# Pairwise bilinear embedding interactions followed by a three-layer MLP

A Trainium2 kernel in raw Bass, and a series of changes to it. Each change is traced through the code, then its result is given.

The batch of 2048 runs as four chunks of 512, and in each chunk 20 tiles of two embedding fields are gathered by gpsimd into `rows` (four tiles of chunk 0 are looked up by one-hot matmuls instead) and transposed by PE into PSUM, from where the scalar engine copies them into `e_t`. Each chunk then walks 200 items, 136 units and 64 wides: PE multiplies by pair weights into a seven-bank PSUM ring, and the vector engine multiplies the result with the partner embedding. Unit products are summed over partitions by `sum_group`; wide products are reduced into `z_b` by the scalar or vector engine and turned by `turn_half`. The scalar engine copies both into ten `z_t` slots, from which the MLP of the previous chunk runs as seven steps spread over the items of the next. Every order between engines is a counted semaphore, with wait values computed from the tables `T_NUMBER`, `Z_NUMBER`, `BANKS` and `PLACE`.

## The inputs

The reference program's inputs, by name, type and shape:

~~~text
dense_ctx: float32 [2048, 16]
ids: int32 [2048, 40]
tbl_0: float32 [125000, 64]
tbl_1: float32 [125000, 64]
tbl_2: float32 [125000, 64]
tbl_3: float32 [1000, 64]
tbl_4: float32 [1000, 64]
tbl_5: float32 [1250, 64]
tbl_6: float32 [1250, 64]
tbl_7: float32 [12500, 64]
tbl_8: float32 [1250, 64]
tbl_9: float32 [12500, 64]
tbl_10: float32 [1250, 64]
tbl_11: float32 [1250, 64]
tbl_12: float32 [1250, 64]
tbl_13: float32 [1250, 64]
tbl_14: float32 [1000, 64]
tbl_15: float32 [1000, 64]
tbl_16: float32 [12500, 64]
tbl_17: float32 [12500, 64]
tbl_18: float32 [12500, 64]
tbl_19: float32 [1000, 64]
tbl_20: float32 [1250, 64]
tbl_21: float32 [1250, 64]
tbl_22: float32 [12500, 64]
tbl_23: float32 [1250, 64]
tbl_24: float32 [1250, 64]
tbl_25: float32 [1000, 64]
tbl_26: float32 [12500, 64]
tbl_27: float32 [1250, 64]
tbl_28: float32 [1250, 64]
tbl_29: float32 [1000, 64]
tbl_30: float32 [1000, 64]
tbl_31: float32 [1000, 64]
tbl_32: float32 [1000, 64]
tbl_33: float32 [1000, 64]
tbl_34: float32 [1250, 64]
tbl_35: float32 [1250, 64]
tbl_36: float32 [1000, 64]
tbl_37: float32 [1000, 64]
tbl_38: float32 [1250, 64]
tbl_39: float32 [1000, 64]
W_top1: float32 [796, 512]
b_top1: float32 [512]
W_top2: float32 [512, 256]
b_top2: float32 [256]
W_top3: float32 [256, 1]
L0_rec_param: float32 [64, 780, 64]
~~~

## The kernel

This version passes the check below.

~~~python
from contextlib import ExitStack
import concourse.bass as bass
from concourse import mybir
F32 = mybir.dt.float32
I32 = mybir.dt.int32
ALU = mybir.AluOpType
ACT = mybir.ActivationFunctionType
AX = mybir.AxisListType
P = 128
E = 64
FIELDS = 40
BATCH = 2048
DENSE = 16
H1, H2 = 512, 256
TILES = FIELDS // 2
NB = 512
CHUNKS = BATCH // NB
BT = NB // P
FIXED = 4
UNITS = [(m, k) for m in range(TILES) for k in range(FIXED if m >= FIXED else 0, m + m % 2)]
NU = len(UNITS)
BLOCKS = [(u, jj) for u, (m, k) in enumerate(UNITS) for jj in ((0, 1) if k < m else (0,))]
NBLK = len(BLOCKS)
BLOCKS_OF = [[b for b, (v, _) in enumerate(BLOCKS) if v == u] for u in range(NU)]
WIDES = [(m, t) for m in range(FIXED, TILES) for t in range(BT)]
NW = len(WIDES)
WIDE_PAIRS = 4 * FIXED
ALL_TILES = CHUNKS * TILES
IDX = FIELDS * BT
PIECE = 12
W_SLOTS = 3
G_SLOTS = 6
RING = 7
PROD_SLOTS = 12
WIDE_SLOTS = 4
REDUCE_LAG = 4
COLS = 4
SUMS = 2 * COLS
GROUPS = -(-NBLK // SUMS)
GROUP_FIRST = [min(SUMS * g, NBLK) for g in range(GROUPS + 1)]
Z_FIRST = [0, 7, 13, 19, 25, GROUPS]
ZS = len(Z_FIRST) - 1
HALVES = WIDE_PAIRS * (TILES - FIXED) // P
ZT = ZS + HALVES
Z_SLOTS = ZT + 3
DENSE_TILE = 3
DENSE_AT = (24, 56)
DENSE_PART = 8
ONE_HOT = (4, 5, 6, 7)
SMALL = (3, 4, 14, 15, 19, 25, 29, 30)
OTHERS = [f for f in range(FIELDS) if f not in SMALL]
FIELD_AT = OTHERS[:2 * ONE_HOT[0]] + list(SMALL) + OTHERS[2 * ONE_HOT[0]:]
HOT_P, HOT_J, HOT_SPLIT = 125, 8, 112
HOT_AT = {0: (4, 5, 6), 2: (7,)}
FIRST_TILES = [4, 5, 6, 7, 0, 1, 2, 3]
KH1, KH2 = H1 // P, H2 // P
STEPS = KH1 + KH2 + 1
TILE_AT = [-23, -14, -14, -1, -1, 8, 8, 8, 20, 20, 29, 37, 56, 66, 75, 75, 112, 112, 150, 171]
STEP_AT = [33, 50, 90, 103, 126, 137, 165]
TURN_LAG = 14
GROUP_LAG = [8, 7, 6, 5, 7, 5, 3, 6, 5, 5, 5, 6, 6, 6, 5, 5, 4, 4, 4, 5, 4, 5, 4, 5, 4, 5, 5, 5, 4, 4, 4, 3, 5]
BEHIND_LAST = 8
def pair(i, j):
    return i * FIELDS - i * (i + 1) // 2 + j - i - 1
def order(c):
    units = [("unit", u) for u in range(NU)]
    wides = [("wide", v) for v in range(NW)]
    head = sum(m < FIXED for m, _ in UNITS)
    if c > 0:
        items = units[:head]
        spread = NU - head - BEHIND_LAST
        for v in range(NW - 1):
            items += [wides[v]] + units[head + spread * v // (NW - 1):head + spread * (v + 1) // (NW - 1)]
        return items + [wides[-1]] + units[head + spread:]
    hot = [item for item in units if UNITS[item[1]][0] in ONE_HOT]
    items = hot + units[:head]
    for m in range(FIXED, TILES):
        row = [item for item in units if UNITS[item[1]][0] == m and item not in hot]
        for t in range(BT):
            items += [wides[(m - FIXED) * BT + t]] + row[len(row) * t // BT:len(row) * (t + 1) // BT]
    return items
ORDERS = [order(c) for c in range(CHUNKS)]
ITEMS = [(c, kind, i) for c in range(CHUNKS) for kind, i in ORDERS[c]]
NI = NU + NW
ALL_ITEMS = len(ITEMS)
PLACE = {item: n for n, item in enumerate(ITEMS)}
def row_of(item):
    _, kind, i = item
    return UNITS[i][0] if kind == "unit" else WIDES[i][0]
FIRST_OF = {}
for _n, _item in enumerate(ITEMS):
    FIRST_OF.setdefault((_item[0], row_of(_item)), _n)
def weight_plan():
    columns, place, pieces, at = [], {}, [], {}
    for c in range(CHUNKS):
        first = True
        for kind, i in ORDERS[c]:
            if kind == "wide" and WIDES[i][1] > 0:
                place[c, kind, i] = place[c, kind, i - 1]
                pieces[place[c, kind, i][0]][2] = PLACE[c, kind, i]
                continue
            size = 1 if kind == "unit" else FIXED
            if first or pieces[-1][1] + size > PIECE:
                if first and c > 1:
                    start = NU + FIXED * (TILES - FIXED)
                else:
                    start = len(columns)
                if not first and c > 1:
                    start = pieces[-1][0] + pieces[-1][1]
                pieces.append([start, 0, 0])
                first = False
            piece = pieces[-1]
            place[c, kind, i] = len(pieces) - 1, piece[1]
            if c < 2:
                m = row_of((c, kind, i))
                columns += [(m, UNITS[i][1])] if kind == "unit" else [(m, k) for k in range(FIXED)]
            piece[1] += size
            piece[2] = max(piece[2], PLACE[c, kind, i])
    return columns, place, pieces
COLUMNS, WEIGHT_PLACE, PIECES = weight_plan()
MLP_BEHIND = 2 * W_SLOTS
IDX_BEHIND = {c: 2 + W_SLOTS + min(WEIGHT_PLACE[c - 1, kind, i][0] for kind, i in ORDERS[c - 1]) for c in range(2, CHUNKS)}
def through(n):
    return 2 * (n + 1)
def unit_place(c, u):
    first = [v for v in range(NU) if UNITS[v][0] in ONE_HOT] if c == 0 else []
    return first.index(u) if u in first else u + sum(v > u for v in first)
UNIT_ORDER = [sorted(range(NU), key=lambda u: unit_place(c, u)) for c in range(CHUNKS)]
UNIT_PLACE = [[UNIT_ORDER[c].index(u) for u in range(NU)] for c in range(CHUNKS)]
BLOCK_ORDER = [[b for u in UNIT_ORDER[c] for b in BLOCKS_OF[u]] for c in range(CHUNKS)]
def z_tile_of(g):
    return max(t for t in range(ZS) if Z_FIRST[t] <= g)
def group_of(b):
    return max(g for g in range(GROUPS) if GROUP_FIRST[g] <= b)
def z_row(b):
    t = z_tile_of(group_of(b))
    v = b - GROUP_FIRST[Z_FIRST[t]]
    return t, 32 * (v % COLS) + 2 * (v // COLS)
def pairs_of(b):
    u, jj = BLOCKS[b]
    m, k = UNITS[u]
    if k < m:
        return [(2 * k + f, 2 * m + jj) for f in range(2)]
    return [(2 * m - 2, 2 * m - 1), (2 * m, 2 * m + 1)]
def prep_at(tile):
    c, m = divmod(tile, TILES)
    if c == 0:
        first = FIRST_OF[0, 5 if m == 4 else max(m, 1)]
        return first if m <= ONE_HOT[-1] else first - m
    return c * NI + TILE_AT[m]
def group_at(group):
    c, g = divmod(group, GROUPS)
    return last_of_group(group) + GROUP_LAG[g]
def last_of_group(group):
    c, g = divmod(group, GROUPS)
    return PLACE[c, "unit", BLOCKS[BLOCK_ORDER[c][GROUP_FIRST[g + 1] - 1]][0]]
def groups_with(c, place):
    return c * GROUPS + group_of(BLOCK_ORDER[c].index(BLOCKS_OF[UNIT_ORDER[c][place]][-1])) + 1
def turn_at(half):
    c, h = divmod(half, HALVES)
    return PLACE[c, "wide", NW // HALVES * (h + 1) - 1] + TURN_LAG
def reduced_by_vector(c, v):
    m, t = WIDES[v]
    return c == 0 and (t == 3 and m < 12 or t == 1 and m < 8)
def fixed_slot(c):
    return c % 2 * FIXED
def slot_of(tile):
    c, m = divmod(tile, TILES)
    if m < FIXED:
        return fixed_slot(c) + m, c // 2 + 1
    n = c * (TILES - FIXED) + m - FIXED - len(ONE_HOT)
    return 2 * FIXED + n % G_SLOTS, n // G_SLOTS + 1
def last_reader(c, m):
    return max(PLACE[c, kind, i] for kind, i in ORDERS[c]
               if (m in UNITS[i] or UNITS[i] == (m + 1, m + 1) if kind == "unit" else m == WIDES[i][0]))
TILE_ORDER = FIRST_TILES + list(range(len(FIRST_TILES), ALL_TILES))
T_NUMBER = {tile: n for n, tile in enumerate(TILE_ORDER)}
GATHERED = [tile for tile in range(ALL_TILES) if tile not in ONE_HOT]
TILES_AT = {}
for _t in TILE_ORDER:
    TILES_AT.setdefault(prep_at(_t), []).append(_t)
STEPS_AT = {(_c + 1) * NI + STEP_AT[_s]: (_c, _s) for _c in range(CHUNKS - 1) for _s in range(STEPS)}
HALVES_ALL = CHUNKS * HALVES
TURNS_AT = {turn_at(_h): _h for _h in range(HALVES_ALL)}
Z_ORDER = [item for _, item in sorted(
    [(group_at(c * GROUPS + Z_FIRST[t + 1] - 1) + 0.5, (c, t)) for c in range(CHUNKS) for t in range(ZS)]
    + [(turn_at(h), (h // HALVES, ZS + h % HALVES)) for h in range(HALVES_ALL)])]
Z_NUMBER = {item: n for n, item in enumerate(Z_ORDER)}
def z_all(c):
    return max(Z_NUMBER[c, t] for t in range(ZT)) + 1
def bank_plan():
    takers = []
    for n in range(ALL_ITEMS):
        takers += [("tile", t) for t in TILES_AT.get(n, ())]
        if n in STEPS_AT:
            c, s = STEPS_AT[n]
            takers.append(("step", c * STEPS + s))
        if n in TURNS_AT:
            takers.append(("turn", TURNS_AT[n]))
        takers += [("item", n)] * 2
    takers.append(("step", (CHUNKS - 1) * STEPS))
    takers += [("turn", h) for h in range(HALVES_ALL) if turn_at(h) >= ALL_ITEMS]
    takers += [("step", (CHUNKS - 1) * STEPS + s) for s in range(1, STEPS)]
    banks, before, owner = {}, {}, [None] * RING
    for i, taker in enumerate(takers):
        banks.setdefault(taker, []).append(i % RING)
        before.setdefault(taker, []).append(owner[i % RING])
        owner[i % RING] = taker
    return banks, before
BANKS, BEFORE = bank_plan()
def tiles_of(item):
    c, kind, i = item
    if kind == "wide":
        return [*range(FIXED), WIDES[i][0]]
    m, k = UNITS[i]
    return [m, k] if k < m else [m, m - 1]
def tile_waits():
    waits, most = {}, 0
    for n, item in enumerate(ITEMS):
        need = max(T_NUMBER[item[0] * TILES + m] for m in tiles_of(item)) + 1
        if need > most:
            waits[n] = most = need
    return waits
TILE_WAITS = tile_waits()
def bilinear_tower(nc, tables, idx, hot_ids, dense_t, weights, w1z, b1c, w2p, b2c, w3c, out):
    with ExitStack() as ctx:
        def sb(name, shape, dt=F32):
            return ctx.enter_context(nc.sbuf_tensor(name, shape, dt))
        def ps(name, shape):
            return ctx.enter_context(nc.psum_tensor(name, shape, F32))
        def sem(name):
            return ctx.enter_context(nc.semaphore(name))
        idx_now = sb("idx_now", [P, 2, IDX], I32)
        rows = sb("rows", [P, 2 * FIXED + G_SLOTS, BT, 2 * E])
        e_t = sb("e_t", [P, TILES, NB])
        w = sb("w", [P, W_SLOTS, PIECE * P])
        prod = sb("prod", [P, PROD_SLOTS, 2, NB])
        wide_prod = sb("wide_prod", [P, WIDE_SLOTS, 2, NB])
        z_b = sb("z_b", [P, HALVES, BT, P])
        z_t = sb("z_t", [P, Z_SLOTS, NB])
        w1 = sb("w1", [P, ZT * H1])
        w2 = sb("w2", [P, KH1, H2])
        w3 = sb("w3", [P, KH2])
        b1 = sb("b1", [P, KH1])
        b2 = sb("b2", [P, KH2])
        h1 = sb("h1", [P, KH1, NB])
        h2 = sb("h2", [P, KH2, NB])
        ident = sb("ident", [P, P])
        strip = sb("strip", [P, 62])
        first_row = sb("first_row", [P, 1], I32)
        first_row_f = sb("first_row_f", [P, 1])
        y = h1[0:1, 0, :]
        hot_table = [z_t[0:HOT_P, q, :] for q in range(len(SMALL))]
        hot_idx = [(h1[:, q, :] if q < KH1 else h2[:, q - KH1, :] if q < KH1 + KH2
                    else z_t[:, q + len(SMALL) - KH1 - KH2, :]).bitcast(I32) for q in range(len(SMALL))]
        hot = [wide_prod[0:HOT_P, q // 2, q % 2, :] for q in range(2 * WIDE_SLOTS)]
        ring = ps("ring", [P, RING, NB])
        z_ps = ps("z_ps", [P, NB])
        consts = sem("consts")
        strip_written = sem("strip_written")
        idx_in = sem("idx_in")
        mlp_in = sem("mlp_in")
        gathered = [sem(f"gathered{i}") for i in range(2 * FIXED + G_SLOTS)]
        w_in = [sem(f"w_in{i}") for i in range(W_SLOTS)]
        dense_in = sem("dense_in")
        hot_in = [sem(f"hot_in{i}") for i in range(len(ONE_HOT))]
        hot_ready = sem("hot_ready")
        hot_used = sem("hot_used")
        rows_known = sem("rows_known")
        transposed = sem("transposed")
        e_ready = sem("e_ready")
        t_ready = sem("t_ready")
        t_free = sem("t_free")
        summed = sem("summed")
        reduced_s = sem("reduced_s")
        reduced_v = sem("reduced_v")
        turned = sem("turned")
        z_copied = sem("z_copied")
        step_ps = sem("step_ps")
        step_done = sem("step_done")
        y_out = sem("y_out")
        block = ctx.enter_context(nc.Block())
        def wait_reduced(engine, wides):
            by_vector = sum(reduced_by_vector(*divmod(v, NW)) for v in range(wides))
            if by_vector:
                engine.wait_ge(reduced_v, by_vector)
            if wides > by_vector:
                engine.wait_ge(reduced_s, wides - by_vector)
        @block.sync
        def _(sp):
            def load(piece):
                slot = piece % W_SLOTS
                start, n, _ = PIECES[piece]
                sp.dma_start(w[:, slot, :n * P], weights[:, start * P:(start + n) * P]).then_inc(w_in[slot], 16)
            def load_idx(c):
                sp.dma_start(idx_now[:, c % 2, :], idx[:, c * IDX:c * IDX + IDX]).then_inc(idx_in, 16)
            def load_tables(i):
                for h in range(2):
                    table = tables[2 * ONE_HOT[i] + h].rearrange("(p j) e -> p (j e)", j=HOT_J)
                    for part in (slice(0, HOT_SPLIT), slice(HOT_SPLIT, HOT_P)):
                        sp.dma_start(z_t[part, 2 * i + h, :], table[part, :]).then_inc(hot_in[i], 16)
            load_idx(0)
            for i in range(2):
                load_tables(i)
            load(0)
            for i in range(2, len(ONE_HOT)):
                load_tables(i)
            sp.wait_ge(transposed, T_NUMBER[0] + 1)
            load_idx(1)
            for piece in range(1, W_SLOTS):
                load(piece)
            for piece in range(W_SLOTS, len(PIECES)):
                sp.wait_ge(t_ready, through(PIECES[piece - W_SLOTS][2]))
                load(piece)
                if piece == MLP_BEHIND:
                    for dst, src in ((b1[:, :], b1c), (b2[:, :], b2c), (w3[:, :], w3c), (w2[:, :, :], w2p),
                                     (w1[:, :], w1z)):
                        sp.dma_start(dst, src).then_inc(mlp_in, 16)
                for c in range(2, CHUNKS):
                    if piece == IDX_BEHIND[c]:
                        sp.wait_ge(transposed, (c - 1) * TILES)
                        load_idx(c)
        @block.gpsimd
        def _(pool):
            nc.gpsimd.memset(ident[:, :], 0.0).then_inc(consts, 1)
            pool.wait_ge(consts, 1)
            nc.gpsimd.affine_select(out=ident[:, :], in_=ident[:, :], compare_op=ALU.not_equal, fill=1.0,
                                    base=0, pattern=[[-1, P]], channel_multiplier=1).then_inc(consts, 1)
            nc.gpsimd.iota(first_row[:, :], [[1, 1]], base=0, channel_multiplier=HOT_J).then_inc(rows_known, 1)
            pool.wait_ge(idx_in, 16)
            for tile in GATHERED:
                c, m = divmod(tile, TILES)
                slot, use = slot_of(tile)
                if c > 0 and m == 0:
                    pool.wait_ge(idx_in, 16 * (c + 1))
                if m < FIXED and use > 1:
                    pool.wait_ge(t_free, through(PLACE[c - 2, "wide", NW - 1]))
                elif use > 1:
                    last = max(t for t in GATHERED if t < tile and slot_of(t)[0] == slot)
                    pool.wait_ge(transposed, T_NUMBER[last] + 1)
                for f in range(2):
                    for t in range(BT):
                        col = (m * 2 + f) * BT + t
                        nc.gpsimd.indirect_dma_start(
                            out=rows[:, slot, t, E * f:E * f + E], out_offset=None, in_=tables[m * 2 + f],
                            in_offset=bass.IndirectOffsetOnAxis(ap=idx_now[:, c % 2, col:col + 1], axis=0),
                        ).then_inc(gathered[slot], 16)
                    if c > 0 or m > 0 or f > 0:
                        pool.wait_ge(gathered[slot], 16 * BT * (f + 1 + 2 * (use - 1)))
        @block.scalar
        def _(act):
            for i in range(len(ONE_HOT)):
                for h in range(2):
                    q = 2 * i + h
                    act.dma_start(hot_idx[q], hot_ids[q:q + 1, :].broadcast_to([P, NB])).then_inc(hot_in[i], 16)
            def prepare(tile):
                c, m = divmod(tile, TILES)
                act.wait_ge(transposed, T_NUMBER[tile] + 1)
                if c > 0:
                    act.wait_ge(t_free, through(last_reader(c - 1, m)))
                nc.scalar.activation(e_t[:, m, :], ring[:, BANKS["tile", tile][0], :], ACT.Copy).then_inc(e_ready, 1)
            def z_slot(c, t):
                number = Z_NUMBER[c, t]
                if number >= Z_SLOTS:
                    act.wait_ge(step_ps, Z_ORDER[number - Z_SLOTS][0] * STEPS + KH1)
                return number % Z_SLOTS
            def copy_z(c, t):
                slot = z_slot(c, t)
                act.wait_ge(summed, c * GROUPS + Z_FIRST[t + 1])
                nc.scalar.activation(z_t[:, slot, :], z_ps[:, :], ACT.Copy).then_inc(z_copied, 1)
                if t == DENSE_TILE:
                    act.wait_ge(z_copied, Z_NUMBER[c, t] + 1)
                    for part, row in enumerate(DENSE_AT):
                        act.dma_start(z_t[row:row + DENSE_PART, slot, :],
                                      dense_t[DENSE_PART * part:DENSE_PART * part + DENSE_PART,
                                              c * NB:c * NB + NB]).then_inc(dense_in, 16)
            def copy_half(half):
                c, h = divmod(half, HALVES)
                slot = z_slot(c, ZS + h)
                act.wait_ge(turned, half + 1)
                nc.scalar.activation(z_t[:, slot, :], ring[:, BANKS["turn", half][0], :],
                                     ACT.Copy).then_inc(z_copied, 1)
            def reduce(c, v):
                m, t = WIDES[v]
                h, first = divmod((m - FIXED) * WIDE_PAIRS, P)
                slot = (c * NW + v) % WIDE_SLOTS
                if v % (NW // HALVES) == 0 and c > 0:
                    act.wait_ge(turned, (c - 1) * HALVES + h + 1)
                act.wait_ge(t_free, through(PLACE[c, "wide", v]))
                for jj in range(2):
                    for i in range(2 * FIXED):
                        products = wide_prod[:, slot, jj, E * i:E * i + E]
                        col = first + 2 * FIXED * jj + i
                        last = nc.scalar.activation(products, products, ACT.Copy, accum_out=z_b[:, h, t, col:col + 1])
                last.then_inc(reduced_s, 1)
            def finish_step(c, s):
                src = ring[:, BANKS["step", c * STEPS + s][0], :]
                act.wait_ge(step_ps, c * STEPS + s + 1)
                if s < KH1:
                    if s == 0 and c > 0:
                        act.wait_ge(y_out, 16 * c)
                    nc.scalar.activation(h1[:, s, :], src, ACT.Relu, bias=b1[:, s:s + 1]).then_inc(step_done, 1)
                elif s < KH1 + KH2:
                    h = s - KH1
                    nc.scalar.activation(h2[:, h, :], src, ACT.Relu, bias=b2[:, h:h + 1]).then_inc(step_done, 1)
                else:
                    nc.scalar.activation(y, src[0:1, :], ACT.Copy).then_inc(step_done, 1)
                    act.wait_ge(step_done, (c + 1) * STEPS)
                    act.dma_start(out[:, c * NB:c * NB + NB], y).then_inc(y_out, 16)
            for n in range(ALL_ITEMS + max(GROUP_LAG) + 1):
                for tile in TILES_AT.get(n, ()):
                    prepare(tile)
                if n == NI:
                    act.wait_ge(mlp_in, 5 * 16)
                if n in STEPS_AT:
                    finish_step(*STEPS_AT[n])
                if n in TURNS_AT and n < ALL_ITEMS:
                    copy_half(TURNS_AT[n])
                for c, t in Z_ORDER:
                    if t < ZS and group_at(c * GROUPS + Z_FIRST[t + 1] - 1) == n:
                        copy_z(c, t)
                done = n - REDUCE_LAG
                if 0 <= done < ALL_ITEMS and ITEMS[done][1] == "wide":
                    c, _, v = ITEMS[done]
                    if not reduced_by_vector(c, v):
                        reduce(c, v)
            for half in range(HALVES_ALL):
                if turn_at(half) >= ALL_ITEMS:
                    copy_half(half)
            c = CHUNKS - 1
            for s in range(STEPS):
                finish_step(c, s)
            act.wait_ge(y_out, 16 * CHUNKS)
        @block.vector
        def _(dve):
            nc.vector.memset(strip[:, :], 0.0).then_inc(strip_written, 1)
            dve.wait_ge(strip_written, 1)
            nc.vector.memset(strip[0:E, 30:31], 1.0).then_inc(strip_written, 1)
            nc.vector.memset(strip[E:P, 31:32], 1.0).then_inc(strip_written, 1)
            def unit(n, c, u):
                m, k = UNITS[u]
                number = c * NU + UNIT_PLACE[c][u]
                if number >= PROD_SLOTS:
                    dve.wait_ge(summed, groups_with(*divmod(number - PROD_SLOTS, NU)))
                dst, banks = prod[:, number % PROD_SLOTS, :, :], BANKS["item", n]
                for j, bank in enumerate(banks):
                    dve.wait_ge(t_ready, 2 * n + j + 1)
                    if k == m:
                        half = slice(E * j, E * j + E)
                        nc.vector.tensor_tensor(dst[half, 0, :], ring[half, bank, :], e_t[half, m - 1 + j, :],
                                                ALU.mult).then_inc(t_free, 1)
                    else:
                        nc.vector.tensor_tensor(dst[:, j, :], ring[:, bank, :], e_t[:, k, :],
                                                ALU.mult).then_inc(t_free, 1)
            def wide(n, c, v):
                m, t = WIDES[v]
                number = c * NW + v
                if number >= WIDE_SLOTS:
                    wait_reduced(dve, number - WIDE_SLOTS + 1)
                dst = wide_prod[:, number % WIDE_SLOTS, :, :].rearrange("p j (k f) -> p j k f", k=FIXED)
                src = ring[:, :, :].rearrange("p b (k f) -> p b k f", k=FIXED)
                for j, bank in enumerate(BANKS["item", n]):
                    dve.wait_ge(t_ready, 2 * n + j + 1)
                    nc.vector.tensor_tensor(dst[:, j, :, :], src[:, bank, :, :],
                                            rows[:, fixed_slot(c):fixed_slot(c) + FIXED, t, :],
                                            ALU.mult).then_inc(t_free, 1)
            def reduce(n, c, v):
                m, t = WIDES[v]
                h, first = divmod((m - FIXED) * WIDE_PAIRS, P)
                if v % (NW // HALVES) < BT and c > 0:
                    dve.wait_ge(turned, (c - 1) * HALVES + h + 1)
                dve.wait_ge(t_free, through(n))
                nc.vector.tensor_reduce(z_b[:, h, t, first:first + WIDE_PAIRS],
                                        wide_prod[:, (c * NW + v) % WIDE_SLOTS, :, :].rearrange(
                                            "p j (i f) -> p (j i) f", f=E), AX.X, ALU.add).then_inc(reduced_v, 1)
            def one_hot(tile):
                i = ONE_HOT.index(tile)
                dve.wait_ge(hot_in[i], 6 * 16)
                for j in range(HOT_J):
                    for h in range(2):
                        number = (i * HOT_J + j) * 2 + h
                        if number >= len(hot):
                            before = number - len(hot)
                            if before % (2 * HOT_J) == 2 * HOT_J - 1:
                                dve.wait_ge(transposed, T_NUMBER[ONE_HOT[before // (2 * HOT_J)]] + 1)
                            else:
                                dve.wait_ge(hot_used, before + 1 - before // (2 * HOT_J))
                        nc.vector.tensor_scalar(hot[number % len(hot)], hot_idx[2 * i + h][0:HOT_P, :], first_row_f[0:HOT_P, :],
                                                float(j), ALU.subtract, ALU.is_equal).then_inc(hot_ready, 1)
            dve.wait_ge(rows_known, 1)
            nc.vector.tensor_copy(first_row_f[:, :], first_row[:, :]).then_inc(rows_known, 1)
            dve.wait_ge(rows_known, 2)
            for n, (c, kind, i) in enumerate(ITEMS):
                for tile in HOT_AT.get(n, ()):
                    one_hot(tile)
                if kind == "unit":
                    unit(n, c, i)
                else:
                    wide(n, c, i)
                if n > 0 and ITEMS[n - 1][1] == "wide" and reduced_by_vector(ITEMS[n - 1][0], ITEMS[n - 1][2]):
                    reduce(n - 1, ITEMS[n - 1][0], ITEMS[n - 1][2])
        @block.tensor
        def _(pe):
            pe.wait_ge(consts, 2)
            pe.wait_ge(strip_written, 3)
            def take_bank(taker, i=0):
                before, bank = BEFORE[taker][i], BANKS[taker][i]
                if before is not None:
                    kind, n = before
                    if kind == "turn":
                        pe.wait_ge(z_copied, Z_NUMBER[n // HALVES, ZS + n % HALVES] + 1)
                    elif kind == "item":
                        pe.wait_ge(t_free, 2 * n + BANKS[before].index(bank) + 1)
                    else:
                        pe.wait_ge(*{"tile": (e_ready, T_NUMBER.get(n, 0) + 1), "step": (step_done, n + 1)}[kind])
                return ring[:, bank, :]
            def look_up_tile(tile):
                i = ONE_HOT.index(tile)
                dst = take_bank(("tile", tile))
                pe.wait_ge(hot_in[i], 6 * 16)
                for j in range(HOT_J):
                    for h in range(2):
                        number = (i * HOT_J + j) * 2 + h
                        pe.wait_ge(hot_ready, number + 1)
                        last = nc.tensor.matmul(dst[E * h:E * h + E, :], hot_table[2 * i + h][:, E * j:E * j + E],
                                                hot[number % len(hot)], start=j == 0, stop=j == HOT_J - 1)
                        if (j, h) != (HOT_J - 1, 1):
                            last.then_inc(hot_used, 1)
                last.then_inc(transposed, 1)
            def transpose_tile(tile):
                slot, use = slot_of(tile)
                pe.wait_ge(gathered[slot], use * 2 * BT * 16)
                dst = take_bank(("tile", tile))
                for t in range(BT):
                    last = nc.tensor.transpose(dst[:, P * t:P * t + P], rows[:, slot, t, :], ident[:, :])
                last.then_inc(transposed, 1)
            def turn_half(half):
                wait_reduced(pe, (half + 1) * (NW // HALVES))
                dst = take_bank(("turn", half))
                for t in range(BT):
                    last = nc.tensor.transpose(dst[:, P * t:P * t + P], z_b[:, half % HALVES, t, :], ident[:, :])
                last.then_inc(turned, 1)
            def bilinear(n, c, kind, i):
                m = row_of((c, kind, i))
                if n in TILE_WAITS:
                    pe.wait_ge(e_ready, TILE_WAITS[n])
                piece, o = WEIGHT_PLACE[c, kind, i]
                slot = piece % W_SLOTS
                if o == 0:
                    pe.wait_ge(w_in[slot], 16 * (piece // W_SLOTS + 1))
                diagonal = kind == "unit" and UNITS[i][1] == m
                for b, jj in enumerate((1, 0) if diagonal else (0, 1)):
                    field = slice(E * jj, E * jj + E)
                    dst = take_bank(("item", n), b)
                    if kind == "unit":
                        nc.tensor.matmul(dst, w[field, slot, P * o:P * o + P],
                                         e_t[field, m - 1 if diagonal and b == 0 else m, :],
                                         start=True, stop=True).then_inc(t_ready, 1)
                    else:
                        t = WIDES[i][1]
                        nc.tensor.matmul(dst, e_t[field, m, P * t:P * t + P],
                                         w[field, slot, P * o:P * o + FIXED * P],
                                         start=True, stop=True).then_inc(t_ready, 1)
            def sum_group(group):
                c, g = divmod(group, GROUPS)
                t = z_tile_of(g)
                if g == Z_FIRST[t] and group > 0:
                    before = (c, t - 1) if t > 0 else (c - 1, ZS - 1)
                    pe.wait_ge(z_copied, Z_NUMBER[before] + 1)
                pe.wait_ge(t_free, through(last_of_group(group)))
                first, end = GROUP_FIRST[Z_FIRST[t]], GROUP_FIRST[Z_FIRST[t + 1]]
                for i in range(GROUP_FIRST[g], GROUP_FIRST[g + 1]):
                    b = BLOCK_ORDER[c][i]
                    u, jj = BLOCKS[b]
                    col, r = (b - first) % COLS, (b - first) // COLS
                    last = nc.tensor.matmul(z_ps[32 * col:32 * col + 32, :], strip[:, 30 - 2 * r:62 - 2 * r],
                                            prod[:, (c * NU + UNIT_PLACE[c][u]) % PROD_SLOTS, jj, :],
                                            start=i < first + COLS, stop=i + COLS >= end)
                last.then_inc(summed, 1)
            def layer1(c, h, t, dst, start, stop):
                return nc.tensor.matmul(dst, w1[:, t * H1 + P * h:t * H1 + P * h + P],
                                        z_t[:, Z_NUMBER[c, t] % Z_SLOTS, :], start=start, stop=stop)
            def layer2(h, k, dst):
                return nc.tensor.matmul(dst, w2[:, k, P * h:P * h + P], h1[:, k, :], start=k == 0, stop=k == KH1 - 1)
            def layer3(k, dst):
                return nc.tensor.matmul(dst, w3[:, k:k + 1], h2[:, k, :], start=k == 0, stop=k == KH2 - 1)
            def tower_step(c, s):
                dst = take_bank(("step", c * STEPS + s))
                if s < KH1:
                    if s == 0:
                        pe.wait_ge(mlp_in, 5 * 16)
                        pe.wait_ge(z_copied, z_all(c))
                        pe.wait_ge(dense_in, (c + 1) * 32)
                    for t in range(ZT):
                        last = layer1(c, s, t, dst, t == 0, t == ZT - 1)
                elif s < KH1 + KH2:
                    pe.wait_ge(step_done, c * STEPS + KH1)
                    for k in range(KH1):
                        last = layer2(s - KH1, k, dst)
                else:
                    pe.wait_ge(step_done, c * STEPS + KH1 + KH2)
                    for k in range(KH2):
                        last = layer3(k, dst[0:1, :])
                last.then_inc(step_ps, 1)
            group = 0
            for n, (c, kind, i) in enumerate(ITEMS):
                for tile in TILES_AT.get(n, ()):
                    if tile in ONE_HOT:
                        look_up_tile(tile)
                    else:
                        transpose_tile(tile)
                if n in STEPS_AT:
                    tower_step(*STEPS_AT[n])
                if n in TURNS_AT:
                    turn_half(TURNS_AT[n])
                bilinear(n, c, kind, i)
                while group < CHUNKS * GROUPS and group_at(group) <= n:
                    sum_group(group)
                    group += 1
            c = CHUNKS - 1
            early = sorted(range(ZT), key=lambda t: Z_NUMBER[c, t])
            late = [t for t in early if t == ZS - 1 or t >= ZS and turn_at(c * HALVES + t - ZS) >= ALL_ITEMS]
            early = [t for t in early if t not in late]
            first = take_bank(("step", c * STEPS))
            pe.wait_ge(z_copied, max(Z_NUMBER[c, t] for t in early) + 1)
            pe.wait_ge(dense_in, (c + 1) * 32)
            for t in early:
                layer1(c, 0, t, first, t == early[0], False)
            while group < CHUNKS * GROUPS:
                sum_group(group)
                group += 1
            for half in range(HALVES_ALL):
                if turn_at(half) >= ALL_ITEMS:
                    turn_half(half)
            banks = [first] + [take_bank(("step", c * STEPS + s)) for s in range(1, KH1)]
            for s in range(1, KH1):
                for t in early:
                    layer1(c, s, t, banks[s], t == early[0], False)
            pe.wait_ge(z_copied, z_all(c))
            for s in range(KH1):
                for t in late:
                    last = layer1(c, s, t, banks[s], False, t == late[-1])
                last.then_inc(step_ps, 1)
            banks = [take_bank(("step", c * STEPS + s)) for s in range(KH1, STEPS)]
            for k in range(KH1):
                pe.wait_ge(step_done, c * STEPS + k + 1)
                for h in range(KH2):
                    last = layer2(h, k, banks[h])
                    if k == KH1 - 1:
                        last.then_inc(step_ps, 1)
            for k in range(KH2):
                pe.wait_ge(step_done, c * STEPS + KH1 + k + 1)
                last = layer3(k, banks[KH2][0:1, :])
            last.then_inc(step_ps, 1)
def kernel(**inputs):
    import numpy as np
    import concourse.bacc as bacc
    from concourse.bass_utils import run_bass_kernel_spmd
    tables = [np.ascontiguousarray(inputs[f"tbl_{f}"]) for f in FIELD_AT]
    ids = np.asarray(inputs["ids"])[:, FIELD_AT]
    hot_ids = np.ascontiguousarray(ids[:NB, 2 * ONE_HOT[0]:2 * ONE_HOT[-1] + 2].T)
    ids = ids.reshape(CHUNKS, BT, P, FIELDS)
    idx = np.ascontiguousarray(ids.transpose(2, 0, 3, 1).reshape(P, CHUNKS * IDX))
    param = np.asarray(inputs["L0_rec_param"])
    def matrix(p, q):
        p, q = FIELD_AT[p], FIELD_AT[q]
        return param[:, pair(q, p)] if q < p else param[:, pair(p, q)].T
    def pair_at(p, q):
        return pair(*sorted((FIELD_AT[p], FIELD_AT[q])))
    weights = np.zeros((P, len(COLUMNS), 2, E), param.dtype)
    for n, (m, k) in enumerate(COLUMNS):
        if k < m:
            for jj in range(2):
                for f in range(2):
                    weights[E * jj:E * jj + E, n, f] = matrix(2 * m + jj, 2 * k + f)
        else:
            weights[E:P, n, 0] = matrix(2 * m - 1, 2 * m - 2)
            weights[:E, n, 1] = matrix(2 * m, 2 * m + 1)
    weights = weights.reshape(P, len(COLUMNS) * P)
    w_top1 = np.asarray(inputs["W_top1"])
    w1z = np.zeros((ZT, P, H1), w_top1.dtype)
    for b in range(NBLK):
        t, r = z_row(b)
        for f, (i, j) in enumerate(pairs_of(b)):
            w1z[t, r + f] = w_top1[pair_at(i, j)]
    for m in range(FIXED, TILES):
        for jj in range(2):
            for i in range(2 * FIXED):
                h, r = divmod((m - FIXED) * WIDE_PAIRS + 2 * FIXED * jj + i, P)
                w1z[ZS + h, r] = w_top1[pair_at(i, 2 * m + jj)]
    w_dense = w_top1[FIELDS * (FIELDS - 1) // 2:]
    for part, row in enumerate(DENSE_AT):
        w1z[DENSE_TILE, row:row + DENSE_PART] = w_dense[DENSE_PART * part:DENSE_PART * part + DENSE_PART]
    arrays = {
        "idx": idx,
        "hot_ids": hot_ids,
        "dense_t": np.ascontiguousarray(np.asarray(inputs["dense_ctx"]).T),
        "weights": weights,
        "w1z": np.ascontiguousarray(w1z.transpose(1, 0, 2).reshape(P, ZT * H1)),
        "b1c": np.ascontiguousarray(np.asarray(inputs["b_top1"]).reshape(H1 // P, P).T),
        "w2p": np.ascontiguousarray(np.asarray(inputs["W_top2"]).reshape(H1 // P, P, H2).transpose(1, 0, 2)),
        "b2c": np.ascontiguousarray(np.asarray(inputs["b_top2"]).reshape(H2 // P, P).T),
        "w3c": np.ascontiguousarray(np.asarray(inputs["W_top3"]).reshape(H2 // P, P).T),
    }
    nc = bacc.Bacc("TRN2", target_bir_lowering=False, num_devices=1)
    def dram(name, a):
        return nc.dram_tensor(name, a.shape, mybir.dt.from_np(a.dtype), kind="ExternalInput").ap()
    table_aps = [dram(f"tbl_{f}", a) for f, a in enumerate(tables)]
    aps = {name: dram(name, a) for name, a in arrays.items()}
    out = nc.dram_tensor("y_out_dram", (1, BATCH), F32, kind="ExternalOutput").ap()
    bilinear_tower(nc, table_aps, aps["idx"], aps["hot_ids"], aps["dense_t"], aps["weights"], aps["w1z"], aps["b1c"],
                   aps["w2p"], aps["b2c"], aps["w3c"], out)
    arrays.update({f"tbl_{f}": a for f, a in enumerate(tables)})
    r = run_bass_kernel_spmd(nc, [arrays], core_ids=[0])
    return r.results[0]["y_out_dram"].reshape(BATCH, 1)
~~~

## The check

Each version is built for the chip and then run in the instruction-level simulator with its race detector on. The run must end, and the outputs must be finite and agree with the reference within bounds. A version can fail by a data race (a PSUM bank conflict among them), a semaphore race, a deadlock, NaN or inf, wrong values, a read of memory that it has not written, or a refusal by the build. The simulator fills memory that was never written with NaN and refuses most reads of bytes that still belong to an earlier tile.

## Change 1, to the kernel above

~~~diff
--- before.py
+++ after.py
@@ -55,10 +55,10 @@
 FIRST_TILES = [4, 5, 6, 7, 0, 1, 2, 3]
 KH1, KH2 = H1 // P, H2 // P
 STEPS = KH1 + KH2 + 1
-TILE_AT = [-23, -14, -14, -1, -1, 8, 8, 8, 20, 20, 29, 37, 56, 66, 75, 75, 112, 112, 150, 171]
-STEP_AT = [33, 50, 90, 103, 126, 137, 165]
+TILE_AT = [-26, -26, -14, -4, 8, 8, 8, 8, 20, 20, 29, 38, 53, 68, 75, 75, 112, 112, 148, 174]
+STEP_AT = [33, 52, 88, 101, 126, 138, 162]
 TURN_LAG = 14
-GROUP_LAG = [8, 7, 6, 5, 7, 5, 3, 6, 5, 5, 5, 6, 6, 6, 5, 5, 4, 4, 4, 5, 4, 5, 4, 5, 4, 5, 5, 5, 4, 4, 4, 3, 5]
+GROUP_LAG = [8, 8, 7, 5, 8, 6, 3, 6, 6, 6, 5, 4, 3, 4, 3, 5, 3, 4, 3, 5, 4, 7, 5, 3, 4, 5, 3, 4, 4, 5, 3, 3, 5]
 BEHIND_LAST = 8
 def pair(i, j):
     return i * FIELDS - i * (i + 1) // 2 + j - i - 1
@@ -161,7 +161,7 @@
     return PLACE[c, "wide", NW // HALVES * (h + 1) - 1] + TURN_LAG
 def reduced_by_vector(c, v):
     m, t = WIDES[v]
-    return c == 0 and (t == 3 and m < 12 or t == 1 and m < 8)
+    return c == 0 and (t == 3 and m < 12 or t == 1 and m < 8) or c > 0 and v % 8 == 7
 def fixed_slot(c):
     return c % 2 * FIXED
 def slot_of(tile):
~~~

The change retunes `TILE_AT`, `STEP_AT` and `GROUP_LAG`, and gives every eighth wide reduction of the later chunks to the vector engine. Two things are to be checked: whether each vector write into `z_b` in a later chunk is ordered after the `turn_half` that reads the previous chunk's values, and whether tiles at their new places are prepared in `T_NUMBER` order and before their first readers.

For c > 0 the vector engine now reduces v = 7, 15, ..., 63, so `v % (NW // HALVES)` is 7, 15, 23 or 31, never below `BT` = 4, and its own wait on `turned` is not issued. The scalar engine keeps v = 0 and v = 32 and runs `act.wait_ge(turned, (c - 1) * HALVES + h + 1)` before each. On the vector queue, `wide` for v = 7 waits through `wait_reduced` for the first 64c + 4 wides, v = 0 among them; for v = 39 it waits for 64c + 36, v = 32 among them. Every vector write into a half of `z_b` therefore follows that half's `turn_half`.

`TILE_AT` never decreases, from -26 to 174. The next chunk's tiles 0 and 1 also fall on 174, and `TILES_AT` keeps `TILE_ORDER` there. The tightest first readers stand at 8 for tile 4 (placed at 8, and transposed before that item's matmul), 9 for tile 5 (8), 21 for tile 8 (20) and 70 for tile 13 (68). Each precedes its reader, which waits on `e_ready`. The steps still start at 33, behind the previous chunk's last copies by place 9, and no lag exceeds the 8 used before.

Verdict: it passes the check.

Result: the version passed the check.

## Change 2, to the kernel above

~~~diff
--- before.py
+++ after.py
@@ -247,6 +247,7 @@
         h2 = sb("h2", [P, KH2, NB])
         ident = sb("ident", [P, P])
         strip = sb("strip", [P, 62])
+        pad = sb("pad", [P, P])
         first_row = sb("first_row", [P, 1], I32)
         first_row_f = sb("first_row_f", [P, 1])
         y = h1[0:1, 0, :]
@@ -264,6 +265,7 @@
         w_in = [sem(f"w_in{i}") for i in range(W_SLOTS)]
         dense_in = sem("dense_in")
         hot_in = [sem(f"hot_in{i}") for i in range(len(ONE_HOT))]
+        paced = sem("paced")
         hot_ready = sem("hot_ready")
         hot_used = sem("hot_used")
         rows_known = sem("rows_known")
@@ -328,6 +330,7 @@
                                     base=0, pattern=[[-1, P]], channel_multiplier=1).then_inc(consts, 1)
             nc.gpsimd.iota(first_row[:, :], [[1, 1]], base=0, channel_multiplier=HOT_J).then_inc(rows_known, 1)
             pool.wait_ge(idx_in, 16)
+            paused = 0
             for tile in GATHERED:
                 c, m = divmod(tile, TILES)
                 slot, use = slot_of(tile)
@@ -345,8 +348,10 @@
                             out=rows[:, slot, t, E * f:E * f + E], out_offset=None, in_=tables[m * 2 + f],
                             in_offset=bass.IndirectOffsetOnAxis(ap=idx_now[:, c % 2, col:col + 1], axis=0),
                         ).then_inc(gathered[slot], 16)
-                    if c > 0 or m > 0 or f > 0:
-                        pool.wait_ge(gathered[slot], 16 * BT * (f + 1 + 2 * (use - 1)))
+                        if paused > 0:
+                            pool.wait_ge(paced, paused)
+                        nc.gpsimd.memset(pad[:, :], 0.0).then_inc(paced, 1)
+                        paused += 1
         @block.scalar
         def _(act):
             for i in range(len(ONE_HOT)):
~~~

The change removes the gpsimd waits on `gathered` and puts after each gather a `memset` of a new `pad`, each waiting on `paced` for the previous one. Two things are to be checked: whether the gathers that can then be in flight together stay within what the gpsimd DMA queue holds, and whether the remaining waits guard every reuse of `rows` and `idx_now`.

A `rows` slot takes eight gathers per use. New ones follow `pool.wait_ge(transposed, T_NUMBER[last] + 1)`, or for a fixed slot the wait on `t_free` for the last wide of chunk c - 2. Both lie behind the `transpose_tile` that waited for the slot's earlier 128 increments, so at most 14 × 8 = 112 gathers are outstanding. Each moves 128 rows, 9 descriptors per side on each of 16 engines: 144, or 16,128 in all. The Trainium skill (DMA: Bandwidth & Descriptors) puts each ring in 16 partitions with 16-byte descriptors; at 16 KiB a partition that holds 16,384.

Those same two waits order reuse of `rows`, since the second also covers the vector engine's reads of fixed slots. For `idx_now`, `sp.wait_ge(transposed, (c - 1) * TILES)` counts every transpose through chunk c - 2, each issued after its gathers completed, before that half is reloaded.

The writes of `pad` are ordered too: `pool.wait_ge(paced, paused)` asks for one increment from every earlier `memset`.

Verdict: it passes the check.

Result: the version passed the check.

## Change 3, to the kernel above

~~~diff
--- before.py
+++ after.py
@@ -260,7 +260,7 @@
         strip_written = sem("strip_written")
         idx_in = sem("idx_in")
         mlp_in = sem("mlp_in")
-        gathered = [sem(f"gathered{i}") for i in range(2 * FIXED + G_SLOTS)]
+        gathered = [[sem(f"gathered{i}_{f}") for f in range(2)] for i in range(2 * FIXED + G_SLOTS)]
         w_in = [sem(f"w_in{i}") for i in range(W_SLOTS)]
         dense_in = sem("dense_in")
         hot_in = [sem(f"hot_in{i}") for i in range(len(ONE_HOT))]
@@ -328,6 +328,7 @@
                                     base=0, pattern=[[-1, P]], channel_multiplier=1).then_inc(consts, 1)
             nc.gpsimd.iota(first_row[:, :], [[1, 1]], base=0, channel_multiplier=HOT_J).then_inc(rows_known, 1)
             pool.wait_ge(idx_in, 16)
+            under_way = None
             for tile in GATHERED:
                 c, m = divmod(tile, TILES)
                 slot, use = slot_of(tile)
@@ -344,9 +345,10 @@
                         nc.gpsimd.indirect_dma_start(
                             out=rows[:, slot, t, E * f:E * f + E], out_offset=None, in_=tables[m * 2 + f],
                             in_offset=bass.IndirectOffsetOnAxis(ap=idx_now[:, c % 2, col:col + 1], axis=0),
-                        ).then_inc(gathered[slot], 16)
-                    if c > 0 or m > 0 or f > 0:
-                        pool.wait_ge(gathered[slot], 16 * BT * (f + 1 + 2 * (use - 1)))
+                        ).then_inc(gathered[slot][f], 16)
+                    if under_way is not None:
+                        pool.wait_ge(*under_way)
+                    under_way = gathered[slot][f], 16 * BT * use
         @block.scalar
         def _(act):
             for i in range(len(ONE_HOT)):
@@ -529,7 +531,8 @@
                 last.then_inc(transposed, 1)
             def transpose_tile(tile):
                 slot, use = slot_of(tile)
-                pe.wait_ge(gathered[slot], use * 2 * BT * 16)
+                for f in range(2):
+                    pe.wait_ge(gathered[slot][f], use * BT * 16)
                 dst = take_bank(("tile", tile))
                 for t in range(BT):
                     last = nc.tensor.transpose(dst[:, P * t:P * t + P], rows[:, slot, t, :], ident[:, :])
~~~

The change gives each field half of a `rows` slot its own `gathered` semaphore, and gpsimd waits for each batch of gathers only after issuing the next. Two things are to be checked: whether each wait on `gathered[slot][f]` can be met only by the batch it names, and whether the two waits in `transpose_tile` cover all the gathers into the slot.

Each batch is four gathers of 16, so one use adds 64 to one `gathered[slot][f]`. gpsimd issues the next batch and then waits for `16 * BT * use` on the earlier one. That next batch increments another semaphore: field 1 of the same slot, or field 0 of the next tile, whose slot always differs (fixed slots advance one by one, the others cycle through six). The same semaphore is incremented again only at the slot's next use, behind this wait in gpsimd's program order. When the wait runs, 64 * use is reachable only with all four named gathers complete.

`transpose_tile` loops over f and waits for `use * BT * 16` on both semaphores, 64 and 64 per use, which is all eight gathers. The slot's next gathers stand behind `transposed`, or for a fixed slot behind `t_free`, so neither count can be filled by a later use. The final batch, which gpsimd never waits for, is covered by this pair as well. Two batches, eight gathers, are the most in flight.

Verdict: it passes the check.

Result: the version passed the check.

## Change 4, to the kernel above

~~~diff
--- before.py
+++ after.py
@@ -328,6 +328,7 @@
                                     base=0, pattern=[[-1, P]], channel_multiplier=1).then_inc(consts, 1)
             nc.gpsimd.iota(first_row[:, :], [[1, 1]], base=0, channel_multiplier=HOT_J).then_inc(rows_known, 1)
             pool.wait_ge(idx_in, 16)
+            under_way = None
             for tile in GATHERED:
                 c, m = divmod(tile, TILES)
                 slot, use = slot_of(tile)
@@ -345,8 +346,9 @@
                             out=rows[:, slot, t, E * f:E * f + E], out_offset=None, in_=tables[m * 2 + f],
                             in_offset=bass.IndirectOffsetOnAxis(ap=idx_now[:, c % 2, col:col + 1], axis=0),
                         ).then_inc(gathered[slot], 16)
-                    if c > 0 or m > 0 or f > 0:
-                        pool.wait_ge(gathered[slot], 16 * BT * (f + 1 + 2 * (use - 1)))
+                    if under_way is not None:
+                        pool.wait_ge(*under_way)
+                    under_way = gathered[slot], 16 * BT * (f + 1 + 2 * (use - 1))
         @block.scalar
         def _(act):
             for i in range(len(ONE_HOT)):
~~~

The change makes gpsimd wait for each batch of gathers only after issuing the next, keeping one `gathered` semaphore per `rows` slot. Two things are to be checked: whether `transpose_tile` starts only when both fields of its slot have landed, and whether the wait on `gathered[slot]` for the first field can be met only by that field's gathers while the second's are in flight.

`transpose_tile` waits for `use * 2 * BT * 16`, which is 128 per use. A use issues eight gathers of 16, also 128, and the slot's next gathers stand behind `transposed` or, for a fixed slot, `t_free`. The full count can be reached only when both fields have landed, so this place holds.

For the first tile, gpsimd issues the four gathers of field 0 and, `under_way` being None, does not wait. It sets the target 16 * 4 * 1 = 64, issues the four gathers of field 1 on the same `gathered[slot]`, and only then executes `pool.wait_ge(*under_way)`. Eight gathers now feed one semaphore towards 128. The Trainium skill (DMA: Bandwidth & Descriptors) states that each engine posts its own +1, so early completions of a later DMA can fill an earlier one's count. Sixty-four may be reached with part of field 0 still missing.

On a chip this early pass would only let gpsimd issue sooner, since readers of `rows` stand behind the 128; the check still counts the ambiguous wait as a semaphore race.

Verdict: it fails with a semaphore race.

Result: the version failed with a semaphore race.

~~~text
SemaphoreRace: Pool (I-248) waits for semaphore $104 gathered0 >= 64, which can be met by Pool (I-224) (incremented it to 16), Pool (I-227) (incremented it to 32), Pool (I-230) (incremented it to 48), Pool (I-233) (incremented it to 64) and also by Pool (I-236) (incremented it to 80), Pool (I-239) (incremented it to 96), Pool (I-242) (incremented it to 112), Pool (I-245) (incremented it to 128): on hardware the wait may pass after either.
~~~

## Change 5, to the kernel above

~~~diff
--- before.py
+++ after.py
@@ -247,6 +247,7 @@
         h2 = sb("h2", [P, KH2, NB])
         ident = sb("ident", [P, P])
         strip = sb("strip", [P, 62])
+        pad = sb("pad", [P, P])
         first_row = sb("first_row", [P, 1], I32)
         first_row_f = sb("first_row_f", [P, 1])
         y = h1[0:1, 0, :]
@@ -264,6 +265,7 @@
         w_in = [sem(f"w_in{i}") for i in range(W_SLOTS)]
         dense_in = sem("dense_in")
         hot_in = [sem(f"hot_in{i}") for i in range(len(ONE_HOT))]
+        paced = sem("paced")
         hot_ready = sem("hot_ready")
         hot_used = sem("hot_used")
         rows_known = sem("rows_known")
@@ -345,8 +347,7 @@
                             out=rows[:, slot, t, E * f:E * f + E], out_offset=None, in_=tables[m * 2 + f],
                             in_offset=bass.IndirectOffsetOnAxis(ap=idx_now[:, c % 2, col:col + 1], axis=0),
                         ).then_inc(gathered[slot], 16)
-                    if c > 0 or m > 0 or f > 0:
-                        pool.wait_ge(gathered[slot], 16 * BT * (f + 1 + 2 * (use - 1)))
+                        nc.gpsimd.memset(pad[:, :], 0.0)
         @block.scalar
         def _(act):
             for i in range(len(ONE_HOT)):
~~~

The change removes the gpsimd waits on `gathered`, adds a `memset` of a new `pad` after each gather, and declares a semaphore `paced`. Two things are to be checked: whether the gathers left in flight together stay within what the gpsimd DMA queue holds, and whether successive writes of `pad` on gpsimd are ordered as the race detector requires.

Without the waits on `gathered`, a slot still takes new gathers only behind `transposed` or, for fixed slots, `t_free`, after its earlier eight have landed. That allows 14 × 8 = 112 gathers, each 144 descriptors per side: 16,128. A ring of 16 partitions of 16 KiB holds 16,384 descriptors of 16 bytes, so the queue suffices.

`nc.gpsimd.memset(pad[:, :], 0.0)` stands inside `for t in range(BT)`, one write of all 128 partitions after each gather. It carries no increment, and `paced` is declared but neither incremented nor waited on. In the first tile (c = 0, `use` = 1) no wait remains in the loop: between its first `memset` and its second, gpsimd issues just one `indirect_dma_start`. The Trainium skill (GPSIMD Engine Reference) states that consecutive Pool instructions are no barrier between its cores and that a semaphore wait is what orders them. The second write of `pad` is thus unordered with the first, a data race under the detector.

On a chip both would store the same zeros from the same cores, and nothing reads `pad`; only the check's rule is broken.

Verdict: it fails with a data race.

Result: the version failed with a data race.

~~~text
RaceCondition: Single-core race (core 0)
WRITE(pad) without proper synchronization with prior op WRITE(pad) which is Pool instruction #10, but this WRITE is only synchronized with Pool instructions through #5.
Prior Instruction I-225 :  PL Memset out=[dt.float32@pad_set:[[128, 128], [1, 128]]] mode=Const constant=0 
Current Instruction I-229 :  PL Memset out=[dt.float32@pad_set:[[128, 128], [1, 128]]] mode=Const constant=0 
~~~
